# A change to a kernel

A Trainium2 kernel in raw Bass. Each change is traced through the code before it is run; then its result is given, and at the end why.

## The inputs

The reference program's inputs, by name, type and shape:

~~~text
L0_attn_x: float32 [16, 512, 256]
L0_attn_ln1_g: float32 [256]
L0_attn_ln1_b: float32 [256]
L0_attn_ln2_g: float32 [256]
L0_attn_ln2_b: float32 [256]
L0_attn_W_qkv: float32 [256, 768]
L0_attn_W_O: float32 [256, 256]
L0_attn_b_O: float32 [256]
L0_attn_W_ug: float32 [256, 384]
L0_attn_b_ug: float32 [384]
L0_attn_B_w: float32 [256, 128]
L0_attn_A: float32 [128]
L0_attn_C_w: float32 [128, 256]
L0_attn_mlp_W1: float32 [256, 1024]
L0_attn_mlp_b1: float32 [1024]
L0_attn_mlp_W2: float32 [1024, 256]
L0_attn_mlp_b2: float32 [256]
L0_ffn_gate_w: float32 [256, 8]
L0_ffn_dense_1_w: float32 [8, 1024, 256]
L0_ffn_dense_1_b: float32 [8, 1024]
L0_ffn_dense_2_w: float32 [8, 256, 512]
L0_ffn_dense_2_b: float32 [8, 256]
L0_c: float32 [16, 256]
L0_wmod: float32 [256, 1536]
~~~

## The kernel

This version passes the check below. Parts that the changes do not touch are left out, as marked.

~~~python
import math
from contextlib import ExitStack
import concourse.bass as bass
from concourse import mybir
ALU = mybir.AluOpType
ACT = mybir.ActivationFunctionType
AX = mybir.AxisListType
F32 = mybir.dt.float32
F16 = mybir.dt.float16
BF16 = mybir.dt.bfloat16
I32 = mybir.dt.int32
U32 = mybir.dt.uint32
P = 128
D = 256
KD = D // P
L = 512
TT = L // P
# ... lines 18 to 25 left out
E = 8
F = 512
FC = F // P
# ... lines 29 to 35 stand in the diff
BLANK = 3 * ROWS
class Counter:
    def __init__(self, sem, per):
        self.sem, self.per = sem, per
    def at(self, i, n):
        return max(i * self.per + n, 0) if isinstance(i, int) else i * self.per + n
# ... lines 42 to 44 left out
    def sb(self, name, shape, dt=F32):
        return self.ctx.enter_context(self.nc.sbuf_tensor(self.phase + name, shape, dt))
    def ps(self, name, shape, dt=F32):
        return self.ctx.enter_context(self.nc.psum_tensor(self.phase + name, shape, dt))
    def counter(self, name, per=1):
        return Counter(self.ctx.enter_context(self.nc.semaphore(self.phase + name)), per)
def wait_alone(eng, sem, value, passed):
    eng.wait_ge(sem, value).then_inc(passed.sem, 1)
def seed_inverse_root(dve, sig, i, n, var, v, y):
    dve.tensor_scalar(v, var, EPS, None, ALU.add).then_inc(sig.sem, 1)
    dve.wait_ge(sig.sem, sig.at(i, n + 1))
    dve.tensor_scalar(y.bitcast(I32), v.bitcast(I32), 1, None, ALU.logical_shift_right).then_inc(sig.sem, 1)
    dve.wait_ge(sig.sem, sig.at(i, n + 2))
    dve.tensor_scalar(y.bitcast(I32), y.bitcast(I32), -1.0, float(0x5F3759DF), ALU.mult, ALU.add
                      ).then_inc(sig.sem, 1)
def refine_inverse_root(pool, sig, i, n, v, y, a, passed):
    for _ in range(3):
        for op in (lambda: pool.tensor_tensor(a, y, y, ALU.mult),
                   lambda: pool.tensor_tensor(a, a, v, ALU.mult),
                   lambda: pool.tensor_scalar(a, a, -0.5, 1.5, ALU.mult, ALU.add),
                   lambda: pool.tensor_tensor(y, y, a, ALU.mult)):
            op().then_inc(sig.sem, 1)
            n += 1
            wait_alone(pool, sig.sem, sig.at(i, n), passed)
def inverse_root(dve, sig, i, var, v, y, a):
    n = 0
    steps = [lambda: dve.tensor_scalar(v, var, EPS, None, ALU.add),
             lambda: dve.tensor_scalar(y.bitcast(I32), v.bitcast(I32), 1, None, ALU.logical_shift_right),
             lambda: dve.tensor_scalar(y.bitcast(I32), y.bitcast(I32), -1.0, float(0x5F3759DF), ALU.mult, ALU.add),
             lambda: dve.tensor_scalar(v, v, -0.5, None, ALU.mult)]
    for _ in range(3):
        steps += [lambda: dve.tensor_tensor(a, y, y, ALU.mult),
                  lambda: dve.tensor_tensor(a, a, v, ALU.mult),
                  lambda: dve.scalar_tensor_tensor(out=y, in0=a, scalar=1.5, in1=y, op0=ALU.add, op1=ALU.mult)]
    for step in steps:
        step().then_inc(sig.sem, 1)
        n += 1
        dve.wait_ge(sig.sem, sig.at(i, n))
# ... lines 83 to 86 left out
class Startup:
    def __init__(self, nc, ctx, din, w, scratch, out, n_rows, banks):
        self.din, self.w, self.scratch, self.out, self.n_rows, self.pm = din, w, scratch, out, n_rows, banks
        self.NB = din["cT"].shape[2]
# ... lines 91 to 100 left out
        self.cT = m.sb("cT", [P, KD, self.NB])
        self.th = m.sb("th", [P, KD, self.NB])
        self.sc = m.sb("sc", [P, KD, self.NB])
        self.mod = m.sb("mod", [self.NB, 6 * D])
# ... lines 105 to 110 left out
        self.parts = m.sb("parts", [1, 3, 3, D], BF16)
# ... lines 112 to 126 stand in the diff
        self.made = m.counter("made")
# ... lines 128 to 136 left out
    def load_modulation(self, act):
        act.dma_start(self.cT[:], self.din["cT"]).then_inc(self.c_in.sem, 16)
        src = self.din["wmod"].rearrange("(k p) n -> p k n", p=P)
# ... lines 140 to 142 left out
    def load_job(self, sp, j):
        _, src, plus = self.jobs[j]
# ... lines 145 to 147 left out
    def load_vectors(self, sp):
        w, din = self.w, self.din
        for dst, src in ((w["g1"], din["ln1_g"]), (w["b1"], din["ln1_b"]), (w["bu"], din["b_u"]), (w["A"], din["A"]),
                         (w["g2"], din["ln2_g"]), (w["b2"], din["ln2_b"]), (w["mb1"], din["mlp_b1"])):
# ... lines 152 to 156 left out
        sp.dma_start(self.scratch["mod"][:, 0:2 * D], self.mod[:, 0:2 * D]).then_inc(self.mod_out.sem, 16)
    def store_rest(self, sp):
        sp.wait_ge(self.mod_sb.sem, 13)
        sp.dma_start(self.scratch["mod"][:, 2 * D:], self.mod[:, 2 * D:]).then_inc(self.mod_out.sem, 16)
# ... lines 161 to 169 left out
    def store_blanks(self, sp):
        sp.wait_ge(self.blanked.sem, 3)
        queue, out, xs = self.scratch["queue"], self.out, self.scratch["xs"]
        sp.dma_start(queue.rearrange("(p n) d -> p n d", n=BLANK), self.blank[0:queue.shape[0] // BLANK, :, :]
                     ).then_inc(self.blank_out.sem, 16)
        for dst, width in ((xs, 2 * D), (out, D)):
            sp.dma_start(dst[self.n_rows:self.n_rows + ROWS, :].rearrange("(r p) d -> p r d", p=P),
# ... lines 177 to 183 stand in the diff
            act.wait_ge(self.summed.sem, 1)
# ... lines 185 to 187 left out
    def low_part(self, eng, j, done):
        dst = self.jobs[j][0]
# ... lines 190 to 196 stand in the diff
                last = pe.matmul(self.pm[n][0:self.NB, :], self.sc[:, k, :], self.wmod[:, k, n * 512:(n + 1) * 512],
# ... lines 198 to 208 stand in the diff
    def raise_scale(self, dve, half, done):
        scale_ = self.mod[:, (3 * half + 1) * D:(3 * half + 2) * D]
        dve.wait_ge(self.mod_sb.sem, done)
        dve.tensor_scalar(scale_, scale_, 1.0, None, ALU.add).then_inc(self.mod_sb.sem, 1)
    def floor_gate(self, dve, half, done):
        gate_ = self.mod[:, (3 * half + 2) * D:(3 * half + 3) * D]
        dve.wait_ge(self.mod_sb.sem, done)
        dve.tensor_scalar(self.sgn[:], gate_, 0.0, 2.0, ALU.is_ge, ALU.mult).then_inc(self.mod_sb.sem, 1)
        dve.tensor_scalar(self.neg[:], gate_, -1.0, None, ALU.mult).then_inc(self.mod_sb.sem, 1)
        dve.wait_ge(self.mod_sb.sem, done + 2)
# ... lines 219 to 230 left out
    def add_drive(self, dve):
        src = self.stage[2]
# ... lines 233 to 251 left out
    def constants(self, pool):
        n = 0
        def step(ins):
            nonlocal n
            n += 1
            ins.then_inc(self.filled.sem, 1)
            pool.wait_ge(self.filled.sem, n)
        step(pool.memset(self.w["identf"][:], 1.0))
        step(pool.affine_select(out=self.w["identf"][:], in_=self.w["identf"][:], compare_op=ALU.is_equal, fill=0.0,
                                base=0, pattern=[[-1, P]], channel_multiplier=1))
# ... lines 262 to 288 left out
        step(pool.affine_select(out=self.w["pick"][:], in_=self.w["pick"][:], compare_op=ALU.is_equal, fill=0.0,
                                base=0, pattern=[[-1, 4], [0, P]], channel_multiplier=1))
        step(pool.memset(self.w["before"][:], 1.0))
        step(pool.affine_select(out=self.w["before"][:], in_=self.w["before"][:], compare_op=ALU.is_gt, fill=0.0,
                                base=0, pattern=[[1, P]], channel_multiplier=-1))
# ... lines 294 to 302 left out
        pool.sem_inc(self.made.sem, 1)
    def blanks(self, pool):
        pool.memset(self.zeros[:], 0.0).then_inc(self.blanked.sem, 1)
        pool.memset(self.blank[:], 0.0).then_inc(self.blanked.sem, 1)
# ... lines 307 to 325 stand in the diff
        xTh, xTl, V, mx = (w[n] for n in ("xTh", "xTl", "V", "mx"))
        Kt = m.sb("Kt", [P, 2, 2, L], F16)
        Kz = w["Kz"]
        drv = m.sb("drv", [P, L])
        st = m.sb("st", [P, L])
        sth = m.sb("sth", [P, L], F16)
        stl = m.sb("stl", [P, L], F16)
        prob = m.sb("prob", [P, 2, PAIRS * P])
        rden = m.sb("rden", [P, 2, KD, WIN])
        on = m.sb("on", [P, 2, KD, WIN])
# ... lines 336 to 342 stand in the diff
        pm = m.ps("pm", [P, 512])
        maxT = pm[:, 0:P // 2].bitcast(BF16)
        x_bank = k_bank = [sc[:, 0, :], sc[:, 1, :]]
        q_bank = [pj[:, 0, :], pj[:, 1, :]]
        drive_bank = sc[:, 2, :]
        v_bank = [sc[:, 3, :], pj[:, 0, :], pj[:, 1, :], pv[:]]
        gate_bank = [pj[:, 0, :], pj[:, 1, :]]
# ... lines 350 to 359 stand in the diff
        h_kept = m.counter("h_kept", 16)
        xT_mm = m.counter("xT_mm", 2)
# ... lines 362 to 391 left out
        gate_sb = m.counter("gate_sb", 2)
# ... lines 393 to 402 stand in the diff
        steps = range(NW + 3)
# ... lines 404 to 412 left out
        def _(sp):
# ... lines 414 to 416 left out
            def load_tile(b, t):
                sp.dma_start(x[:, t, :], din["x"][bass.ds(b, 1), t * P:(t + 1) * P, :].rearrange(
                    "a p d -> (a p) d")).then_inc(x_in.sem, 16)
# ... lines 420 to 425 stand in the diff
            def body(b, more):
                sp.wait_ge(k_lo.sem, k_lo.at(b, 2))
                for j in range(4):
                    r = slice(32 * j, 32 * j + 32)
# ... lines 430 to 432 left out
                sp.wait_ge(x1_sb.sem, x1_sb.at(b, 0))
# ... lines 434 to 440 left out
                for n, (part, t) in enumerate((("gate", 0), ("gate", 1), ("x", 0), ("gate", 2), ("x", 1), ("gate", 3),
# ... lines 442 to 446 left out
                    if part == "gate":
                        sp.dma_start(scratch["xs"][bass.ds(b * L + t * P, P), D:2 * D], gate
# ... lines 449 to 454 stand in the diff
                sp.dma_start(scratch["x1"][bass.ds(b, 1), :, :].rearrange("a (t p) d -> p (a t) d", p=P),
                             x1[:]).then_inc(x1_out.sem, 16)
# ... lines 457 to 468 left out
            body(0, True)
# ... lines 470 to 477 stand in the diff
        @block.tensor
        def _(pe):
            def transpose_x(b):
                pe.wait_ge(s_norm1.sem, s_norm1.at(b, 4))
                pe.wait_ge(maxed.sem, maxed.at(b, 0))
                for k in range(KD):
# ... lines 484 to 486 left out
                    last.then_inc(xT_mm.sem, 1)
# ... lines 488 to 655 left out
        def _(act):
            def affine(b):
                for k in range(KD):
                    act.wait_ge(xT_mm.sem, xT_mm.at(b, k + 1))
                    if k == 0:
                        act.wait_ge(xT_lo.sem, xT_lo.at(b, 0))
                    act.activation(xTf[:, k, :], x_bank[k], ACT.Identity, bias=w["b1"][:, k:k + 1],
                                   scale=w["g1"][:, k:k + 1]).then_inc(xT_f.sem, 1)
# ... lines 664 to 669 stand in the diff
                    act.copy(Kt[:, 0, c, :], k_bank[c]).then_inc(k_hi.sem, 1)
            def open_gates(b, u):
                act.wait_ge(gate_mm.sem, gate_mm.at(b, u + 1))
                if u == 0:
                    act.wait_ge(x1_sb.sem, x1_sb.at(b, 0))
                act.activation(mix[:, 2 * u:2 * u + 2, :].rearrange("p t d -> p (t d)"), gate_bank[u],
                               ACT.Tanh, scale=0.5).then_inc(gate_sb.sem, 1)
            def body(b, last):
# ... lines 678 to 691 left out
                for s in steps:
                    if 0 <= s - 1 < NW:
                        n = s - 1
                        act.wait_ge(k_scores.sem, k_scores.at(b, n + 1))
                        act.activation(prob[:, n % 2, :].rearrange("p (c j) -> p c j", c=2), sc[:, 2:4, :],
                                       ACT.Exp, scale=SCALE).then_inc(exped.sem, 1)
# ... lines 698 to 702 left out
                    if 0 <= s - 3 < NW:
# ... lines 704 to 709 stand in the diff
# ... lines 710 to 720 left out
# ... lines 721 to 735 stand in the diff
        def layer_norms(dve, b, part):
# ... lines 737 to 741 left out
            if part == 2:
                dve.wait_ge(xT_mm.sem, xT_mm.at(b, 0))
# ... lines 744 to 754 left out
        def _(dve):
# ... lines 756 to 760 left out
            def mix_tokens(b, t):
# ... lines 762 to 764 left out
                dve.scalar_tensor_tensor(out=mix[:, t, :], in0=mix[:, t, :], scalar=1.0, in1=out_bank[t][:, 0:D],
                                         op0=ALU.add, op1=ALU.mult).then_inc(gated.sem, 1)
# ... lines 767 to 770 left out
            def low_keys(b):
                for c in range(2):
                    dve.wait_ge(k_hi.sem, k_hi.at(b, c + 1))
# ... lines 774 to 779 stand in the diff
                for c in range(2):
                    dve.wait_ge(q_hi.sem, q_hi.at(b, 2 * c + 2))
                    for par in range(2):
                        dve.scalar_tensor_tensor(out=Ql[:, c, :, par, :], in0=by_window(q_bank[c]),
                                                 scalar=w["parity"][:, par:par + 1], in1=Qh[:, c, :, par, :],
                                                 op0=ALU.mult, op1=ALU.subtract).then_inc(q_lo.sem, 1)
                if not last:
                    layer_norms(dve, b + 1, 2)
                for s in steps:
# ... lines 789 to 799 left out
                    if 0 <= s - 3 < NW:
# ... lines 801 to 804 left out
                        if n > 1:
# ... lines 806 to 814 stand in the diff
                    if s == 0:
                        dve.wait_ge(drive_sb.sem, drive_sb.at(b, 1))
                        dve.wait_ge(st_lo.sem, st_lo.at(b, 0))
                        dve.tensor_tensor_scan(st[:], w["A"][:, 0:1].to_broadcast([P, L]), drv[:], 0.0, ALU.mult,
                                               ALU.add).then_inc(scanned.sem, 1)
# ... lines 820 to 825 left out
# ... lines 826 to 840 stand in the diff
                                      ALU.mult).then_inc(done.sem, 1)
# ... lines 842 to 845 left out
            dve.wait_ge(s_seed.sem, SEED)
# ... lines 847 to 854 left out
            for n, (i, op) in enumerate(((1, ALU.mult), (0, ALU.add))):
                src = nrm if i == 1 else h
# ... lines 857 to 861 left out
            dve.wait_ge(s_seed.sem, 2 * SEED)
# ... lines 863 to 871 left out
# ... lines 872 to 879 stand in the diff
                pool.tensor_tensor(h[:], nrm[:], shsc[:, 1:2, :].to_broadcast([P, TT, D]), ALU.mult
                                   ).then_inc(s_h.sem, 1)
                pool.wait_ge(s_h.sem, s_h.at(b, 1))
                pool.tensor_tensor(h[:], h[:], shsc[:, 0:1, :].to_broadcast([P, TT, D]), ALU.add
                                   ).then_inc(s_h.sem, 1)
            def body(b, last):
                if not last:
                    inverse_deviation(b + 1, 0)
# ... lines 888 to 905 stand in the diff
            start.constants(pool)
# ... lines 907 to 915 stand in the diff
HB = 4
POOLED = (0, 1, 2, 3)
def mlp(nc, din, w, x_w, scratch, out, NB, keep, capacity):
# ... lines 919 to 933 stand in the diff
        hd = [m.sb(n, [P, FMC, L], F16) for n in ("hidh", "hidl")]
        stage = m.sb("stage", [P, PIECE])
        piece = expert_pieces(din, x_w, stage)
        x2 = m.sb("x2", [P, TT, D])
        h2 = m.sb("h2", [P, TT, D])
# ... lines 939 to 957 left out
# ... lines 958 to 970 stand in the diff
# ... lines 971 to 980 left out
        s_h2 = m.counter("s_h2", TT)
# ... lines 982 to 1004 left out
        def half(ap, t):
            return ap[:, t % 2, 0:D]
        def rows_of(ap, b):
            return ap[bass.ds(b, 1), :, :].rearrange("a (t p) d -> p (a t) d", p=P)
        def token_rows(ap, b, lo, hi):
# ... lines 1010 to 1021 stand in the diff
                sp.wait_ge(x2_sb.sem, x2_sb.at(b, 0))
                sp.dma_start(xb[:], rows_of(scratch["x1"], b)).then_inc(xb_in.sem, 16)
                sp.dma_start(x[:], rows_of(din["x"], b)).then_inc(xb_in.sem, 16)
                sp.dma_start(ga[:], scratch["mod"][bass.ds(b, 1), 2 * D:3 * D].rearrange("a (i d) -> a i d", i=1)
                             .to_broadcast([P, 1, D])).then_inc(xb_in.sem, 16)
# ... lines 1027 to 1040 stand in the diff
                                            w["identf"][:])
                    last.then_inc(xT_mm.sem, 1)
# ... lines 1043 to 1111 left out
        def _(act):
# ... lines 1113 to 1117 left out
            def x_parts(b):
                for k in range(KD):
                    act.wait_ge(xT_mm.sem, xT_mm.at(b, k + 1))
                    act.activation(xTf[:, k, :], pj[:, k, :], ACT.Identity, bias=w["b2"][:, k:k + 1],
                                   scale=w["g2"][:, k:k + 1]).then_inc(xT_f.sem, 1)
# ... lines 1123 to 1168 left out
            act.wait_ge(x2_out.sem, 16 * NB)
# ... lines 1170 to 1214 stand in the diff
                dve.wait_ge(row_out.sem, row_out.at(a, 0))
                dve.wait_ge(hT_mm.sem, hT_mm.at(a, 0))
                dve.tensor_copy(rows[:, :, 0, :], h2[:]).then_inc(row_hi.sem, 1)
                dve.wait_ge(row_hi.sem, row_hi.at(a, 1))
                dve.tensor_tensor(rows[:, :, 1, :], h2[:], rows[:, :, 0, :], ALU.subtract).then_inc(row_lo.sem, 1)
            def choose(a):
                n = 0
                def step(ins, wait=True):
                    nonlocal n
                    ins.then_inc(route.sem, 1)
                    n += 1
                    if wait:
                        wait_alone(dve, route.sem, route.at(a, n), dve_passed)
# ... lines 1228 to 1240 left out
            def place(a):
# ... lines 1242 to 1261 left out
                for k, sign in ((0, 0.5), (1, -0.5)):
                    dve.tensor_scalar(entry[:, :, k, 1], gap[:], sign, 0.5, ALU.mult, ALU.add).then_inc(route.sem, 1)
                dve.wait_ge(counted.sem, counted.at(a, 1))
                dve.tensor_scalar(ids[:], ids[:], float(L), None, ALU.add).then_inc(counted.sem, 1)
# ... lines 1266 to 1271 left out
            def add_x1(b, t):
                if t == 0:
                    dve.wait_ge(xb_in.sem, xb_in.at(b, 48))
# ... lines 1275 to 1290 stand in the diff
                        dve.tensor_tensor(hd[1][:, c, :], hid[:, c % HB, :], hd[0][:, c, :], ALU.subtract
                                          ).then_inc(hid_lo.sem, 1)
                if behind >= 1:
# ... lines 1294 to 1303 left out
                if behind >= 2:
                    choose(b - 2)
                add_x1(b, 3)
                for n, (_, area, places) in enumerate(piece(b)):
# ... lines 1308 to 1321 stand in the diff
            for a in (NB - 2, NB - 1):
# ... lines 1323 to 1325 left out
        def _(pool):
            def send(a):
                wait_alone(pool, counted.sem, counted.at(a, 1), pool_passed)
                wait_alone(pool, route.sem, route.at(a, 20), pool_passed)
# ... lines 1330 to 1362 left out
def plan(nc, keep, capacity, n_tiles):
    with ExitStack() as ctx:
# ... lines 1365 to 1368 left out
        tile, ex, before, first = (row(n, n_tiles) for n in ("tile", "ex", "before", "first"))
# ... lines 1370 to 1404 left out
                lambda: dve.tensor_copy(keep["tiles"][:, 0, :], ex[:]),
                lambda: dve.tensor_copy(keep["tiles"][:, 1, :], first[:]),
# ... lines 1407 to 1410 left out
    half = FC // 2
# ... lines 1412 to 1451 left out
def experts(nc, w, x, keep, scratch, out, capacity, n_tiles):
# ... lines 1453 to 1458 left out
    with ExitStack() as ctx:
# ... lines 1460 to 1472 left out
        py = m.ps("py", [P, 2, 512])
# ... lines 1474 to 1483 left out
        passed = m.counter("passed")
# ... lines 1485 to 1499 left out
            return eng.value_load(keep["tiles"][0:1, 0, bass.ds(tile, 1)], min_val=0, max_val=E - 1)
        def row_of(eng, tile):
            return eng.value_load(keep["tiles"][0:1, 1, bass.ds(tile, 1)], min_val=0, max_val=last_row)
# ... lines 1503 to 1596 left out
        def _(dve):
            def body(tile, i, s):
# ... lines 1599 to 1608 left out
                def low(q):
# ... lines 1610 to 1670 left out
def program(nc, din, out, scratch, NB):
    capacity = NB * L + ROWS
    with ExitStack() as ctx:
        m = Memory(nc, ctx, "w_")
        w = {}
        keep = {"base": m.sb("base", [P, E]), "tiles": m.sb("tiles", [1, 2, n_tiles(NB)], I32)}
        def const(name, shape, dt=F32):
# ... lines 1678 to 1683 left out
        with ExitStack() as dense:
# ... lines 1685 to 1687 left out
            const("before", [P, P], BF16)
# ... lines 1689 to 1694 stand in the diff
                m = Memory(nc, mixer_only, "w_")
# ... lines 1696 to 1710 left out
                for name in ("xTh", "xTl"):
                    const(name, [P, KD, WIN + L], F16)
# ... lines 1713 to 1719 stand in the diff
                 "b1": m.sb("b1", [P, E, 2 * FC]), "b2": m.sb("b2", [P, E, D])}
            mlp(nc, din, w, x, scratch, out, NB, keep, capacity)
            plan(nc, keep, capacity, n_tiles(NB))
            expert_weights(nc, din, x, NB)
# ... lines 1724 to 1728 left out
    NB = a["x"].shape[0]
# ... lines 1730 to 1746 left out
def build(nc, arrays):
    NB = arrays["x"].shape[0]
    capacity = NB * L + ROWS
    din = {n: nc.dram_tensor(f"in_{n}", v.shape, mybir.dt.from_np(v.dtype), kind="ExternalInput").ap()
           for n, v in arrays.items()}
    out = nc.dram_tensor("out", (NB * L + ROWS, D), F32, kind="ExternalOutput").ap()
# ... lines 1753 to 1759 stand in the diff
# ... lines 1760 to 1764 left out
    NB = arrays["x"].shape[0]
# ... lines 1766 to 1768 left out
~~~

## The check

Each version is built for the chip and then run in the instruction-level simulator with its race detector on. The run must end, and the outputs must be finite and agree with the reference within bounds. A version can fail by a data race, a semaphore race, a deadlock, NaN or inf, wrong values, a read of memory that it has not written, or a refusal by the build. The simulator fills memory that was never written with NaN and refuses most reads of bytes that still belong to an earlier tile.

## Change 1, to the kernel above

~~~diff
--- before.py
+++ after.py
@@ -29,7 +29,7 @@
 EPS = 1e-5
 MASKED = -1e30
 SCALE = DH ** -0.5
-SEED, NEWTON = 3, 12
+SEED, NEWTON, SHIFT = 3, 12, 2
 ROOT = 13
 PIECE = 2 * F + FC // 2 * D
 ROWS = 256
@@ -112,15 +112,13 @@
         self.c_in = m.counter("c_in")
         self.b_in = m.counter("b_in")
         self.v_in = m.counter("v_in")
-        self.tanh_c = m.counter("tanh_c")
-        self.silu_c = m.counter("silu_c")
+        self.c_made = m.counter("c_made")
         self.mod_mm = m.counter("mod_mm")
         self.mod_sb = m.counter("mod_sb")
         self.mod_out = m.counter("mod_out")
         self.summed = m.counter("summed")
         self.high = m.counter("high")
         self.low = m.counter("low")
-        self.low_late = m.counter("low_late")
         self.grouped = m.counter("grouped")
         self.shaped = m.counter("shaped")
         self.filled = m.counter("filled")
@@ -177,7 +175,7 @@
                          self.zeros[:, :, 0:width]).then_inc(self.blank_out.sem, 16)
     def tanh(self, act):
         act.wait_ge(self.c_in.sem, 16)
-        act.activation(self.th[:], self.cT[:], ACT.Tanh, scale=0.5).then_inc(self.tanh_c.sem, 1)
+        act.activation(self.th[:], self.cT[:], ACT.Tanh, scale=0.5).then_inc(self.c_made.sem, 1)
     def high_part(self, act, j):
         dst, _, plus = self.jobs[j]
         if plus is not None:
@@ -190,7 +188,7 @@
         eng.wait_ge(self.high.sem, j + 1)
         eng.tensor_tensor(dst[1][:], self.stage[j][:], dst[0][:], ALU.subtract).then_inc(done.sem, 1)
     def modulation(self, pe):
-        pe.wait_ge(self.silu_c.sem, 2)
+        pe.wait_ge(self.c_made.sem, 3)
         for n in range(3):
             pe.wait_ge(self.mod_in[n].sem, 16)
             for k in range(KD):
@@ -198,11 +196,11 @@
                                  start=(k == 0), stop=(k == KD - 1))
             last.then_inc(self.mod_mm.sem, 1)
     def silu(self, dve):
-        dve.wait_ge(self.tanh_c.sem, 1)
+        dve.wait_ge(self.c_made.sem, 1)
         dve.scalar_tensor_tensor(out=self.sc[:], in0=self.th[:], scalar=1.0, in1=self.cT[:], op0=ALU.add,
-                                 op1=ALU.mult).then_inc(self.silu_c.sem, 1)
-        dve.wait_ge(self.silu_c.sem, 1)
-        dve.tensor_scalar(self.sc[:], self.sc[:], 0.5, None, ALU.mult).then_inc(self.silu_c.sem, 1)
+                                 op1=ALU.mult).then_inc(self.c_made.sem, 1)
+        dve.wait_ge(self.c_made.sem, 2)
+        dve.tensor_scalar(self.sc[:], self.sc[:], 0.5, None, ALU.mult).then_inc(self.c_made.sem, 1)
     def copy_modulation(self, dve, n):
         dve.wait_ge(self.mod_mm.sem, n + 1)
         dve.tensor_copy(self.mod[:, n * 512:(n + 1) * 512], self.pm[n][0:self.NB, :]).then_inc(self.mod_sb.sem, 1)
@@ -307,19 +305,20 @@
         pool.wait_ge(self.blanked.sem, 2)
         pool.iota(self.blank[:, :, 0:1].bitcast(I32), pattern=[[0, BLANK // ROWS], [1, ROWS]], base=self.n_rows,
                   channel_multiplier=0).then_inc(self.blanked.sem, 1)
-def mixer(nc, din, w, scratch, out, NB):
+def mixer(nc, din, w, keep, scratch, out, NB):
     with ExitStack() as ctx:
         m = Memory(nc, ctx, "mixer_")
         x = m.sb("x", [P, TT, D])
         shsc = m.sb("shsc", [P, 2, D])
-        nrm = m.sb("nrm", [P, TT, D])
+        nrm, x1 = keep["nrm"], keep["x1"]
         h = m.sb("h", [P, TT, D])
         hres = m.sb("hres", [P, TT, D])
-        stats = m.sb("stats", [P, TT, 6])
-        mv = m.sb("mv", [P, TT, 2])
-        ve = m.sb("ve", [P, TT])
-        rs = m.sb("rs", [P, TT])
-        nt = m.sb("nt", [P, TT])
+        stats = m.sb("stats", [P, 2 * TT, 6])
+        mv = m.sb("mv", [P, 2 * TT, 2])
+        ve = m.sb("ve", [P, 2 * TT])
+        rs = m.sb("rs", [P, 2 * TT])
+        nt = m.sb("nt", [P, 2 * TT])
+        off = m.sb("off", [P, TT])
         xTf = m.sb("xTf", [P, KD, L])
         Qh = m.sb("Qh", [P, 2, NW, 2, WIN], F16)
         Ql = m.sb("Ql", [P, 2, NW, 2, WIN], F16)
@@ -336,7 +335,6 @@
         oTh = m.sb("oTh", [P, 2, L], F16)
         oTl = m.sb("oTl", [P, 2, L], F16)
         mix = m.sb("mix", [P, TT, D])
-        x1 = m.sb("x1", [P, TT, D])
         sc = m.ps("sc", [P, 4, 512])
         pj = m.ps("pj", [P, 2, 512])
         pv = m.ps("pv", [P, 512])
@@ -350,10 +348,12 @@
         out_bank = [pm[:], sc[:, 2, :], sc[:, 3, :], pv[:]]
         x_in = m.counter("x_in", 16 * TT + 16)
         dve_passed, pool_passed = m.counter("dve_passed"), m.counter("pool_passed")
-        s_stats = m.counter("s_stats", 8)
-        s_aggr = m.counter("s_aggr", 8)
+        s_moments = m.counter("s_moments", 16)
+        x1_moments = m.counter("x1_moments", 8)
+        n1_sb = m.counter("n1_sb", TT)
+        n1_out, x1_out, n1_in = keep["n1_out"], keep["x1_out"], keep["n1_in"]
         s_seed = m.counter("s_seed", 2 * SEED)
-        s_rstd = m.counter("s_rstd", 2 * NEWTON)
+        s_rstd = m.counter("s_rstd", 2 * NEWTON + SHIFT)
         s_norm0 = m.counter("s_norm0", 4)
         s_h = m.counter("s_h", 2)
         s_norm1 = m.counter("s_norm1", 4)
@@ -393,10 +393,8 @@
         gated = m.counter("gated", TT)
         mixed = m.counter("mixed", TT)
         x1_sb = m.counter("x1_sb", TT)
-        x1_out = m.counter("x1_out", 16)
         gate_out = m.counter("gate_out", 16 * TT)
         h_first = m.counter("h_first")
-        root_first = m.counter("root_first")
         start = Startup(nc, ctx, din, w, scratch, out, NB * L, [pm[:], pv[:], sc[:, 3, :]])
         block = ctx.enter_context(nc.Block(no_gpsimd_drain=True))
         pvT = [bank[:, 0:2 * KD * WIN].rearrange("p (v g q) -> p v g q", v=2, g=KD) for bank in (pv, pj[:, 1, :])]
@@ -420,6 +418,9 @@
             def load_x(b):
                 for t in range(TT):
                     load_tile(b, t)
+            def store_n1(b, t):
+                sp.dma_start(scratch["n1"][bass.ds(b, 1), t * P:(t + 2) * P, :].rearrange("a (t p) d -> p (a t) d", p=P),
+                             x1[:, t:t + 2, :]).then_inc(n1_out.sem, 16)
             def load_modulation(b):
                 row = scratch["mod"][bass.ds(b, 1), 0:2 * D].rearrange("a (i d) -> a i d", i=2)
                 sp.dma_start(shsc[:], row.to_broadcast([P, 2, D])).then_inc(x_in.sem, 16)
@@ -449,6 +450,9 @@
                                      ).then_inc(gate_out.sem, 16)
                     elif more:
                         load_tile(b + 2, t)
+                    if n > 5 and not (isinstance(b, int) and b == 0):
+                        sp.wait_ge(n1_sb.sem, n1_sb.at(b - 1, 2 * n - 10))
+                        store_n1(b - 1, 2 * n - 12)
                 if more:
                     load_modulation(b + 2)
                 sp.wait_ge(x1_sb.sem, x1_sb.at(b, TT))
@@ -470,8 +474,10 @@
             with sp.Fori(1, NB - 2) as b:
                 body(b, True)
             body(NB - 2, False)
+            sp.wait_ge(xT_mm.sem, 2 * NB)
+            sp.wait_ge(n1_out.sem, n1_out.at(NB - 2, 0))
+            sp.dma_start(nrm[:], scratch["n1"][0, :, :].rearrange("(t p) d -> p t d", p=P)).then_inc(n1_in.sem, 16)
             body(NB - 1, False)
-            sp.wait_ge(x1_out.sem, 16 * NB)
             sp.wait_ge(start.blank_out.sem, 48)
             sp.wait_ge(start.v_in.sem, 16 * 7)
             sp.wait_ge(gate_out.sem, 16 * TT * NB)
@@ -664,6 +670,13 @@
                 for k in range(KD):
                     act.wait_ge(xT_f.sem, xT_f.at(b, k + 1))
                     act.copy(xTh[:, k, WIN:], xTf[:, k, :]).then_inc(xT_hi.sem, 1)
+            def normalize_x1(b, tiles):
+                done = (NB, NEWTON) if isinstance(b, int) and b == NB - 2 else (b + 2, 2 * NEWTON)
+                act.wait_ge(s_rstd.sem, s_rstd.at(done[0], done[1] + SHIFT))
+                act.wait_ge(x1_out.sem, x1_out.at(b + 1, 0))
+                for t in tiles:
+                    act.activation(x1[:, t, :], x1[:, t, :], ACT.Identity, bias=off[:, t:t + 1],
+                                   scale=rs[:, TT + t:TT + t + 1]).then_inc(n1_sb.sem, 1)
             def high_keys(b):
                 for c in range(2):
                     act.wait_ge(k_mm.sem, k_mm.at(b, c + 1))
@@ -704,6 +717,8 @@
                         n = s - 3
                         act.wait_ge(o_norm.sem, o_norm.at(b, n + 1))
                         act.copy(oTh[:, :, WIN * n:WIN * n + WIN], on[:, n % 2, :, :]).then_inc(oT_hi.sem, 1)
+                    if s in (6, 7) and not (isinstance(b, int) and b == 0):
+                        normalize_x1(b - 1, (2 * s - 12, 2 * s - 11))
                     if s == NW + 1 and not last:
                         affine(b + 1)
                 if not last:
@@ -721,15 +736,30 @@
             loop(act, body)
         def moments(dve, b, src, tiles):
             for t in tiles:
-                dve.bn_stats(stats[:, t, :], src[:, t, :]).then_inc(s_stats.sem, 1)
+                dve.bn_stats(stats[:, t, :], src[:, t, :]).then_inc(s_moments.sem, 1)
+        def columns_of(b, half):
+            return slice(TT if isinstance(b, int) and b == NB else 0,
+                         2 * TT if half == 1 and not (isinstance(b, int) and b < 2) else TT)
         def aggregate(dve, b, half):
-            wait_alone(dve, s_stats.sem, s_stats.at(b, 4 * half + 4), dve_passed)
+            if not (isinstance(b, int) and b == NB):
+                wait_alone(dve, s_moments.sem, s_moments.at(b, 8 * half + 4), dve_passed)
+                for t in range(TT):
+                    dve.bn_aggr(mv[:, t, :], stats[:, t, :]).then_inc(s_moments.sem, 1)
+                dve.wait_ge(s_moments.sem, s_moments.at(b, 8 * half + 8))
+            cols = columns_of(b, half)
+            if cols.stop > TT:
+                dve.wait_ge(x1_moments.sem, x1_moments.at(b - 1, 0))
+            seed_inverse_root(dve, s_seed, b, 0 if isinstance(b, int) and b == NB else SEED * half, mv[:, cols, 1], ve[:, cols], rs[:, cols])
+        def x1_stats(dve, b):
+            dve.wait_ge(x1_sb.sem, x1_sb.at(b + 1, 0))
             for t in range(TT):
-                dve.bn_aggr(mv[:, t, :], stats[:, t, :]).then_inc(s_aggr.sem, 1)
-            dve.wait_ge(s_aggr.sem, s_aggr.at(b, 4 * half + 4))
-            seed_inverse_root(dve, s_seed, b, SEED * half, mv[:, :, 1], ve[:], rs[:])
+                dve.bn_stats(stats[:, TT + t, :], x1[:, t, :]).then_inc(x1_moments.sem, 1)
+        def x1_mean(dve, b):
+            wait_alone(dve, x1_moments.sem, x1_moments.at(b, 4), dve_passed)
+            for t in range(TT):
+                dve.bn_aggr(mv[:, TT + t, :], stats[:, TT + t, :]).then_inc(x1_moments.sem, 1)
         def normalize(dve, b, src, half, done):
-            dve.wait_ge(s_rstd.sem, s_rstd.at(b, NEWTON * (half + 1)))
+            dve.wait_ge(s_rstd.sem, s_rstd.at(b, NEWTON + half * (NEWTON + SHIFT)))
             for t in range(TT):
                 dve.tensor_scalar(nrm[:, t, :], src[:, t, :], mv[:, t, 0:1], rs[:, t:t + 1], ALU.subtract,
                                   ALU.mult).then_inc(done.sem, 1)
@@ -774,6 +804,7 @@
                     dve.tensor_tensor(Kt[:, 1, c, :], k_bank[c], Kt[:, 0, c, :], ALU.subtract
                                       ).then_inc(k_lo.sem, 1)
             def body(b, last):
+                first = isinstance(b, int) and b == 0
                 if not last:
                     layer_norms(dve, b + 1, 0)
                     layer_norms(dve, b + 1, 1)
@@ -806,9 +837,16 @@
                             dve.wait_ge(oT_lo.sem, oT_lo.at(b, n - 1))
                         dve.tensor_tensor(on[:, n % 2, :, :], pvT[n % 2][:, 0, :, :], rden[:, n % 2, :, :],
                                           ALU.mult).then_inc(o_norm.sem, 1)
+                    if not first:
+                        if s == 1:
+                            x1_stats(dve, b - 1)
+                        if s == 2:
+                            x1_mean(dve, b - 1)
                     if not last:
                         for part in NORMS.get(s, ()):
                             layer_norms(dve, b + 1, part)
+                    elif s == 3:
+                        aggregate(dve, NB, 1)
                     if s < NW:
                         dve.wait_ge(maxT_mm.sem, maxT_mm.at(b, s + 1))
                         dve.tensor_copy(w["shift"][:, s % 2, :], maxT).then_inc(maxT_sb.sem, 1)
@@ -826,15 +864,16 @@
                 if not last:
                     low_keys(b + 1)
             def refine(half):
-                n = 10 * half
-                for step in [lambda: dve.tensor_scalar(ve[:], ve[:], -0.5, None, ALU.mult)] + 3 * [
-                        lambda: dve.tensor_tensor(nt[:], rs[:], rs[:], ALU.mult),
-                        lambda: dve.tensor_tensor(nt[:], nt[:], ve[:], ALU.mult),
-                        lambda: dve.scalar_tensor_tensor(out=rs[:], in0=nt[:], scalar=1.5, in1=rs[:], op0=ALU.add,
+                n = NEWTON * half
+                for step in [lambda: dve.tensor_scalar(ve[:, 0:TT], ve[:, 0:TT], -0.5, None, ALU.mult)] + 3 * [
+                        lambda: dve.tensor_tensor(nt[:, 0:TT], rs[:, 0:TT], rs[:, 0:TT], ALU.mult),
+                        lambda: dve.tensor_tensor(nt[:, 0:TT], nt[:, 0:TT], ve[:, 0:TT], ALU.mult),
+                        lambda: dve.scalar_tensor_tensor(out=rs[:, 0:TT], in0=nt[:, 0:TT], scalar=1.5, in1=rs[:, 0:TT], op0=ALU.add,
                                                          op1=ALU.mult)]:
-                    step().then_inc(root_first.sem, 1)
+                    step().then_inc(s_rstd.sem, 1)
                     n += 1
-                    dve.wait_ge(root_first.sem, n)
+                    dve.wait_ge(s_rstd.sem, n)
+                dve.sem_inc(s_rstd.sem, NEWTON + (SHIFT if half else 0) - 10)
             def normalize_first(src, done):
                 for t in range(TT):
                     dve.tensor_scalar(nrm[:, t, :], src[:, t, :], mv[:, t, 0:1], rs[:, t:t + 1], ALU.subtract,
@@ -872,8 +911,17 @@
         @block.gpsimd
         def _(pool):
             def inverse_deviation(b, half):
-                pool.wait_ge(s_seed.sem, s_seed.at(b, SEED * (half + 1)))
-                refine_inverse_root(pool, s_rstd, b, NEWTON * half, ve[:], rs[:], nt[:], pool_passed)
+                done = 0 if isinstance(b, int) and b == NB else half
+                pool.wait_ge(s_seed.sem, s_seed.at(b, SEED * (done + 1)))
+                cols = columns_of(b, half)
+                refine_inverse_root(pool, s_rstd, b, NEWTON * done, ve[:, cols], rs[:, cols], nt[:, cols], pool_passed)
+                if cols.stop > TT:
+                    n = NEWTON * (done + 1)
+                    pool.tensor_tensor(off[:], mv[:, TT:, 0], rs[:, TT:], ALU.mult).then_inc(s_rstd.sem, 1)
+                    wait_alone(pool, s_rstd.sem, s_rstd.at(b, n + 1), pool_passed)
+                    pool.tensor_scalar(off[:], off[:], -1.0, None, ALU.mult).then_inc(s_rstd.sem, 1)
+                elif half == 1:
+                    pool.sem_inc(s_rstd.sem, SHIFT)
             def modulate(b):
                 pool.wait_ge(s_norm0.sem, s_norm0.at(b, 4))
                 pool.wait_ge(h_kept.sem, h_kept.at(b, 0))
@@ -888,18 +936,17 @@
                     modulate(b + 1)
                 pool.wait_ge(st_hi.sem, st_hi.at(b, 1))
                 pool.tensor_tensor(stl[:], st[:], sth[:], ALU.subtract).then_inc(st_lo.sem, 1)
-                if not last:
-                    inverse_deviation(b + 1, 1)
-                else:
+                inverse_deviation(NB if last else b + 1, 1)
+                if last:
                     for j in range(6, 9):
-                        start.low_part(pool, j, start.low_late)
+                        start.low_part(pool, j, start.low)
                 for n in range(NW):
                     tok = slice(WIN * n, WIN * n + WIN)
                     pool.wait_ge(oT_hi.sem, oT_hi.at(b, n + 1))
                     pool.tensor_tensor(oTl[:, :, tok], on[:, n % 2, :, :], oTh[:, :, tok], ALU.subtract
                                        ).then_inc(oT_lo.sem, 1)
                 pool.wait_ge(h_kept.sem, h_kept.at(b, 16))
-                pool.wait_ge(x1_out.sem, x1_out.at(b, 0))
+                pool.wait_ge(n1_out.sem, n1_out.at(b, 0))
                 for t in range(TT):
                     pool.wait_ge(mixed.sem, mixed.at(b, t + 1))
                     pool.tensor_tensor(x1[:, t, :], mix[:, t, :], hres[:, t, :], ALU.add).then_inc(x1_sb.sem, 1)
@@ -907,9 +954,8 @@
             start.split_rows(pool)
             start.blanks(pool)
             pool.wait_ge(h_first.sem, 8)
-            pool.wait_ge(root_first.sem, 20)
+            pool.wait_ge(s_rstd.sem, 2 * NEWTON + SHIFT)
             pool.sem_inc(s_h.sem, 2)
-            pool.sem_inc(s_rstd.sem, 2 * NEWTON)
             loop(pool, body)
 ROUTE = 20
 GATE_TOP = 9.0 / (1.0 + math.exp(-1.702 * 9.0))
@@ -919,15 +965,14 @@
     assert NB <= 2 * E
     with ExitStack() as ctx:
         m = Memory(nc, ctx, "mlp_")
-        xa = m.sb("xa", [P, TT, D])
         xb = m.sb("xb", [P, TT, D])
         x = m.sb("x", [P, TT, D])
         ga = m.sb("ga", [P, 1, D])
         shsc = m.sb("shsc", [P, 2, D])
-        nrm = m.sb("nrm", [P, TT, D])
-        stats = m.sb("stats", [P, 2, TT, 6])
-        mv = m.sb("mv", [P, 2, TT, 2])
-        ve, rs, nt = (m.sb(n, [P, 2, TT]) for n in ("ve", "rs", "nt"))
+        nrm, x1 = keep["nrm"], keep["x1"]
+        stats = m.sb("stats", [P, TT, 6])
+        mv = m.sb("mv", [P, TT, 2])
+        ve, rs, nt = (m.sb(n, [P, TT]) for n in ("ve", "rs", "nt"))
         xTf = m.sb("xTf", [P, KD, L])
         xT = [m.sb(n, [P, KD, L], F16) for n in ("xTh", "xTl")]
         hid = m.sb("hid", [P, HB, L])
@@ -958,13 +1003,12 @@
         pg = m.ps("pg", [P, 512])
         pp = m.ps("pp", [P, 512])
         base = keep["base"]
-        xa_in = m.counter("xa_in", 16)
+        n1_in, n1_out, x1_out = keep["n1_in"], keep["n1_out"], keep["x1_out"]
         xb_in = m.counter("xb_in", 48)
         sh_in = m.counter("sh_in", 16)
         dve_passed, pool_passed = m.counter("dve_passed"), m.counter("pool_passed")
-        s_stats, s_aggr = m.counter("s_stats", 4), m.counter("s_aggr", 4)
         root = m.counter("root", ROOT)
-        s_norm = m.counter("s_norm", 4)
+        last_norm = m.counter("last_norm")
         t_stats, t_aggr = m.counter("t_stats", 4), m.counter("t_aggr", 4)
         t_norm = m.counter("t_norm", 4)
         xT_mm, xT_f = m.counter("xT_mm", 2), m.counter("xT_f", 2)
@@ -1010,12 +1054,16 @@
             return ap[bass.ds(b * L, L), lo:hi].rearrange("(t p) d -> p t d", p=P)
         @block.sync
         def _(sp):
-            def load_x1(b):
-                sp.dma_start(xa[:], rows_of(scratch["x1"], b)).then_inc(xa_in.sem, 16)
             def body(b, behind, last):
+                if behind == 1:
+                    sp.wait_ge(last_norm.sem, TT)
+                    for t in (0, 2):
+                        sp.dma_start(rows_of(scratch["n1"], NB - 1)[:, t:t + 2, :], x1[:, t:t + 2, :]
+                                     ).then_inc(n1_out.sem, 16)
+                    sp.wait_ge(n1_out.sem, n1_out.at(NB, 0))
                 if not last:
-                    sp.wait_ge(s_norm.sem, s_norm.at(b + 1, 0))
-                    load_x1(b + 1)
+                    sp.wait_ge(xT_mm.sem, xT_mm.at(b, 2))
+                    sp.dma_start(nrm[:], rows_of(scratch["n1"], b + 1)).then_inc(n1_in.sem, 16)
                 sp.wait_ge(piece_lo.sem, piece_lo.at(b, 0))
                 for src, area, _ in piece(b):
                     sp.dma_start(area, src).then_inc(piece_in.sem, 16)
@@ -1027,14 +1075,14 @@
                 sp.wait_ge(s_h2.sem, s_h2.at(b, 0))
                 sp.dma_start(shsc[:], scratch["mod"][bass.ds(b, 1), 3 * D:5 * D]
                              .rearrange("a (i d) -> a i d", i=2).to_broadcast([P, 2, D])).then_inc(sh_in.sem, 16)
-            load_x1(0)
+            sp.wait_ge(x1_out.sem, 16 * NB)
             loop(sp, body)
         @block.tensor
         def _(pe):
             def transpose_x(b):
                 for k in range(KD):
                     if k == 0:
-                        pe.wait_ge(s_norm.sem, s_norm.at(b, 4))
+                        pe.wait_ge(n1_in.sem, n1_in.at(b + 1, 0))
                         pe.wait_ge(hid_f.sem, hid_f.at(b, 0))
                     for t in range(TT):
                         last = pe.transpose(pj[:, k, t * P:(t + 1) * P], nrm[:, t, k * P:(k + 1) * P],
@@ -1170,45 +1218,34 @@
             act.wait_ge(row_out.sem, 16 * NB)
         @block.vector
         def _(dve):
-            def moments_x1(b):
-                dve.wait_ge(xa_in.sem, xa_in.at(b, 16))
+            def last_x1():
+                dve.wait_ge(x1_out.sem, 16 * NB)
                 for t in range(TT):
-                    dve.bn_stats(stats[:, 0, t, :], xa[:, t, :]).then_inc(s_stats.sem, 1)
+                    dve.bn_stats(stats[:, t, :], x1[:, t, :]).then_inc(t_stats.sem, 1)
+                deviations(0)
+                for t in range(TT):
+                    dve.tensor_scalar(x1[:, t, :], x1[:, t, :], mv[:, t, 0:1], rs[:, t:t + 1], ALU.subtract,
+                                      ALU.mult).then_inc(last_norm.sem, 1)
             def moments_x2(a):
                 for t in range(TT):
                     dve.wait_ge(x2_sb.sem, x2_sb.at(a, t + 1))
-                    dve.bn_stats(stats[:, 1, t, :], x2[:, t, :]).then_inc(t_stats.sem, 1)
-            def deviations(passed, of_x1, of_x2):
-                if of_x1 is not None:
-                    dve.wait_ge(s_norm.sem, s_norm.at(of_x1, 0))
-                    wait_alone(dve, s_stats.sem, s_stats.at(of_x1, 4), dve_passed)
-                    for t in range(TT):
-                        dve.bn_aggr(mv[:, 0, t, :], stats[:, 0, t, :]).then_inc(s_aggr.sem, 1)
-                if of_x2 is not None:
-                    dve.wait_ge(s_h2.sem, s_h2.at(of_x2, 0))
-                    wait_alone(dve, t_stats.sem, t_stats.at(of_x2, 4), dve_passed)
-                    for t in range(TT):
-                        dve.bn_aggr(mv[:, 1, t, :], stats[:, 1, t, :]).then_inc(t_aggr.sem, 1)
-                    dve.wait_ge(t_aggr.sem, t_aggr.at(of_x2, 4))
-                if of_x1 is not None:
-                    dve.wait_ge(s_aggr.sem, s_aggr.at(of_x1, 4))
-                k = slice(0 if of_x1 is not None else 1, 2 if of_x2 is not None else 1)
-                inverse_root(dve, root, passed, mv[:, k, :, 1], ve[:, k, :], rs[:, k, :], nt[:, k, :])
-            def norm_x1(b):
-                dve.wait_ge(xT_mm.sem, xT_mm.at(b, 0))
+                    dve.bn_stats(stats[:, t, :], x2[:, t, :]).then_inc(t_stats.sem, 1)
+            def deviations(passed):
+                wait_alone(dve, t_stats.sem, t_stats.at(passed, 4), dve_passed)
                 for t in range(TT):
-                    dve.tensor_scalar(nrm[:, t, :], xa[:, t, :], mv[:, 0, t, 0:1], rs[:, 0, t:t + 1], ALU.subtract,
-                                      ALU.mult).then_inc(s_norm.sem, 1)
+                    dve.bn_aggr(mv[:, t, :], stats[:, t, :]).then_inc(t_aggr.sem, 1)
+                dve.wait_ge(t_aggr.sem, t_aggr.at(passed, 4))
+                inverse_root(dve, root, passed, mv[:, :, 1], ve[:], rs[:], nt[:])
             def scale_x2(a):
                 dve.wait_ge(sh_in.sem, sh_in.at(a, 16))
                 dve.wait_ge(row_lo.sem, row_lo.at(a, 0))
                 for t in range(TT):
-                    dve.scalar_tensor_tensor(out=h2[:, t, :], in0=x2[:, t, :], scalar=mv[:, 1, t, 0:1],
+                    dve.scalar_tensor_tensor(out=h2[:, t, :], in0=x2[:, t, :], scalar=mv[:, t, 0:1],
                                              in1=shsc[:, 1, :], op0=ALU.subtract, op1=ALU.mult).then_inc(t_norm.sem, 1)
             def shift_x2(a):
                 for t in range(TT):
                     dve.wait_ge(t_norm.sem, t_norm.at(a, t + 1))
-                    dve.scalar_tensor_tensor(out=h2[:, t, :], in0=h2[:, t, :], scalar=rs[:, 1, t:t + 1],
+                    dve.scalar_tensor_tensor(out=h2[:, t, :], in0=h2[:, t, :], scalar=rs[:, t:t + 1],
                                              in1=shsc[:, 0, :], op0=ALU.mult, op1=ALU.add).then_inc(s_h2.sem, 1)
             def split_rows(a):
                 dve.wait_ge(s_h2.sem, s_h2.at(a, TT))
@@ -1275,16 +1312,14 @@
                 dve.wait_ge(out_mm.sem, out_mm.at(b, t + 1))
                 dve.tensor_tensor(xb[:, t, :], half(po, t), xb[:, t, :], ALU.add).then_inc(out_sb.sem, 1)
             def body(b, behind, last):
-                if not last:
-                    moments_x1(b + 1)
+                if behind == 0:
+                    last_x1()
                 if behind >= 3:
                     place(b - 3)
                 if behind >= 1:
                     moments_x2(b - 1)
-                if behind >= 1 or not last:
-                    deviations(b + 1, None if last else b + 1, b - 1 if behind >= 1 else None)
-                if not last:
-                    norm_x1(b + 1)
+                    dve.wait_ge(s_h2.sem, s_h2.at(b - 1, 0))
+                    deviations(b)
                 for c in range(FMC):
                     if c not in POOLED:
                         dve.wait_ge(hid_hi.sem, hid_hi.at(b, c + 1))
@@ -1308,14 +1343,12 @@
                     dve.wait_ge(piece_hi.sem, piece_hi.at(b, n + 1))
                     dve.tensor_tensor(places[1], area, places[0], ALU.subtract).then_inc(piece_lo.sem, 1)
             dve.wait_ge(ready.sem, 3)
-            moments_x1(0)
-            deviations(0, 0, None)
-            norm_x1(0)
             low_x(0)
             loop(dve, body)
             place(NB - 3)
             moments_x2(NB - 1)
-            deviations(NB + 1, None, NB - 1)
+            dve.wait_ge(s_h2.sem, s_h2.at(NB - 1, 0))
+            deviations(NB)
             scale_x2(NB - 1)
             shift_x2(NB - 1)
             split_rows(NB - 1)
@@ -1689,6 +1722,9 @@
             const("b23", [P, D], BF16)
             for name, k in (("g1", KD), ("b1", KD), ("g2", KD), ("b2", KD), ("mb1", FMC), ("bu", 1), ("A", 1)):
                 const(name, [P, k])
+            for name in ("nrm", "x1"):
+                keep[name] = m.sb(name, [P, TT, D])
+            keep.update(n1_in=m.counter("n1_in", 16), n1_out=m.counter("n1_out", 32), x1_out=m.counter("x1_out", 16))
             halves("w1", KD, FM)
             halves("w2", FMC, D)
             with ExitStack() as mixer_only:
@@ -1713,7 +1749,7 @@
                 const("Kz", [P, 2, 2, 2, WIN + L], F16)
                 const("V", [P, NW, PAIRS, 2, 2 * DH])
                 const("halfone", [P, 2, 2 * DH])
-                mixer(nc, din, w, scratch, out, NB)
+                mixer(nc, din, w, keep, scratch, out, NB)
             m = Memory(nc, dense, "x_")
             x = {"w1": [m.sb(f"w1{i}", [P, 2 * E, 2 * F], F16) for i in range(2)],
                  "w2": [m.sb(f"w2{i}", [P, 2 * E, FC // 2, D], F16) for i in range(2)],
@@ -1753,7 +1789,7 @@
     queue_rows = E * capacity + ROWS
     queue_rows += -queue_rows % BLANK
     scratch = {}
-    for name, shape, dt in (("mod", (NB, 6 * D), F32), ("x1", (NB, L, D), F32),
+    for name, shape, dt in (("mod", (NB, 6 * D), F32), ("x1", (NB, L, D), F32), ("n1", (NB, L, D), F32),
                             ("xs", (NB * L + ROWS, 2 * D), F32), ("queue", (queue_rows, 2), F32)):
         scratch[name] = nc.dram_tensor(f"scratch_{name}", shape, dt).ap()
     program(nc, din, out, scratch, NB)
~~~

### Trace

1. The hunks in order.
- Constants: SHIFT = 2.
- Startup: `tanh_c` and `silu_c` become `c_made`; `low_late` folds into `low`.
- Mixer tiles: `nrm` and `x1` come from `keep`; `stats`, `mv`, `ve`, `rs`, `nt` get 2*TT columns; `off` is new.
- Counters: `s_moments` (16), `x1_moments` (8), `n1_sb` (4), `s_rstd` per 26.
- SP: `store_n1`, and a prefetch of n1[0] into `nrm`.
- Act: `normalize_x1` writes x1 in place.
- DVE: `x1_stats`, `x1_mean`, `columns_of`, `refine` now on `s_rstd`.
- Pool: `inverse_deviation` with `off`; x1 writes gated by `n1_out`.
- mlp: `xa`, `s_stats`, `s_aggr`, `s_norm` removed; `last_x1`, `last_norm` added; PE waits `n1_in`.
- program/build: `keep` entries and scratch "n1".

2. `c_made`. Act raises it to 1 and DVE waits 1. The first silu op gives 2, DVE waits 2, the second gives 3, PE waits 3. Each increment needs the one before, so no wait can be met by another increment.

3. `low`. Pool adds 3 for j = 6..8 in its last body. The waits on `low` and the other callers are left out. The pool's late increments come after many waits on other engines. No printed line waits on `low`, so nothing is shown to be broken.

4. `s_rstd` at start. refine(0) counts 1..10, then `sem_inc` NEWTON-10 = 2 gives 12. refine(1) starts at n = 12, waits 13..22, then adds 12+2-10 = 4, giving 26. Pool waits 2*12+2 = 26. Every step is waited before the `sem_inc`, so the sequencer increment cannot run ahead of engine work.

5. `s_rstd` in the loop. For b=1, half 0 makes 12 and half 1 reaches 24. `columns_of(1,1)` stops at TT, so `sem_inc` 2 gives 26. For b=2 and up, `off` takes 25 and 26. For b=NB, done=0: twelve Newton steps and two for `off` make 14. Act asks `(NB, NEWTON)` + SHIFT = 14 for x1(NB-2), otherwise (b+2, 26). DVE's half-1 `normalize` asks 12+14 = 26. All agree.

6. `s_moments`: 4 stats, 4 aggr, 4, 4 = 16; waits 4, 8, 12, 16. `x1_moments`: stats to 4, aggr to 8. `aggregate(b+1,1)` waits `x1_moments.at(b,0)`, which is x1(b-1) finished. In the last body, `aggregate(NB,1)` waits 8(NB-1), met by `x1_mean(NB-2)` at s=2, before s=3. In other bodies the step is set by `NORMS`, which is left out; it must be at s≥2, and that is not printed.

7. Can DVE seed `rs[:, TT:]` while Act still reads it? In body b+1 DVE first waits `x1_sb.at(b+1, 0)`. Pool wrote x1(b) only after `n1_out.at(b,0)`, and those stores waited for `n1_sb` of b-1. Act's reads are therefore over. The same chain protects `off`. For `mv[:, TT:]`, DVE rewrites it after `s_rstd` 26, which covers Pool's read.

8. x1 in place. Its raw bytes have two readers. The DMA is covered by Act's `x1_out.at(b+1, 0)`. `bn_stats` is covered by `s_rstd`, whose seed waited for `x1_moments`. Pool overwrites only after both n1 stores. In SP, n=6 waits `n1_sb.at(b-1,2)` and stores tiles 0,1; n=7 waits 4 and stores tiles 2,3. That is 32 per batch, as `n1_out` says.

9. Is there a cycle? In body b, SP waits at n=6 for Act's s=6. Act needs `x1_out` of b-1, stored at the end of SP's body b-1, and `s_rstd`, fed by DVE near s=3 and Pool after `st_lo`. Pool's body b-1 ends with x1(b-1), needing n1(b-2) from Act's body b-1. DVE's wait at s=1 goes backward in b as well. Pool in the last body waits for the seed before `oT_lo`, while DVE first needs `oT_lo.at(b,n-1)` above zero in a body at n=2, s=5. No cycle closes.

10. Do s=6 and 7 exist? The steps are `range(NW + 3)`. NW*WIN = 512, and the bank view 2*KD*WIN fits 512 floats for WIN ≤ 128. The definition is left out. Key tiles of P rows over `WIN + L` suggest WIN=64, NW=8, so steps 0..10.

11. Prefetch of n1[0]. SP waits `xT_mm` 2*NB, so all transposes of `nrm` are done; Pool's norm0 read came before norm1 was written. `n1_out.at(NB-2,0)` has only those stores in flight, so the shared semaphore is exact. DVE writes `nrm` no more in the last body. PE performs that last transpose as part of work for b+1, which needs nothing of SP's last body in printed lines.

12. mlp reads. PE waits `n1_in` 16(b+1), with the first 16 from the mixer. SP loads n1[b+1] after `xT_mm.at(b,2)`. At b=1, n1[NB-1] is stored: 32(NB-1)+32 = 32NB, waited before the load. n1[NB-2] is covered because x1(NB-1) needed `n1_out.at(NB-1,0)`. Raw x1 in DRAM is read after `x1_out` 16*NB at SP's start, which replaces the removed mixer wait.

13. `last_x1`. `t_stats` 4, `t_aggr` 4, `root` 13; later `deviations(b)` asks 4b+4, and the final one 4(NB+1). Counts agree, `ROOT` included. `inverse_root` waits after every step, so `rs` is ready as pointer scalar.

14. DVE reads `mv`, `rs` for `last_norm` in body 0, and `deviations(1)` rewrites them. The printed wait `s_h2.at(0,0)` is zero. Is the overwrite ordered? DVE first passes `t_stats.at(1,4)`, raised by `bn_stats` issued after the `last_norm` ops. The Trainium skill's PSUM page calls the VectorE queue strict FIFO, and its VectorE page says the next op starts after the pipe drains. An earlier read is therefore over once a later op has completed. This rests on engine order, the weakest closure found.

15. Operands: Act bias `off` and scale `rs` are [P,1] fp32 in SBUF; Pool touches SBUF only. Space: `nrm` and `x1` leave the mixer and enter `keep` at equal size; the mixer grows by about 0.2 KiB. mlp loses `xa` and `nrm`, 8 KiB, against 8 KiB kept. First writers: `nrm` by DVE, `x1` by Pool, and columns TT: of `mv` by `x1_mean` before their first read at b=2.

16. Weighing: no fault stands. The riskiest new access is Act's in-place x1 write, closed by `act.wait_ge(x1_out.sem, x1_out.at(b + 1, 0))` with the `s_rstd` wait. Residual risk lies in `NORMS`, the unseen waits on `low`, and step 14. The forecast is a pass.

Verdict before the run: it passes the check (chance of passing: 77 in 100).

### Result

The version passed the check. It also gave the right result on a Trainium2 chip.

## Why change 1 passed

A near version read memory that it had not written, or went out of bounds:

~~~text
RuntimeError: Attempt to read data for sbuf tensor mixer_ve (id: 62) accessed memory that's partially uninitialized
~~~

From that version to this one:

~~~diff
--- before.py
+++ after.py
@@ -756,5 +756,5 @@
                 dve.bn_stats(stats[:, TT + t, :], x1[:, t, :]).then_inc(x1_moments.sem, 1)
         def x1_mean(dve, b):
-            dve.wait_ge(x1_moments.sem, x1_moments.at(b, 4))
+            wait_alone(dve, x1_moments.sem, x1_moments.at(b, 4), dve_passed)
             for t in range(TT):
                 dve.bn_aggr(mv[:, TT + t, :], stats[:, TT + t, :]).then_inc(x1_moments.sem, 1)
@@ -866,8 +866,8 @@
             def refine(half):
                 n = NEWTON * half
-                for step in [lambda: dve.tensor_scalar(ve[:], ve[:], -0.5, None, ALU.mult)] + 3 * [
-                        lambda: dve.tensor_tensor(nt[:], rs[:], rs[:], ALU.mult),
-                        lambda: dve.tensor_tensor(nt[:], nt[:], ve[:], ALU.mult),
-                        lambda: dve.scalar_tensor_tensor(out=rs[:], in0=nt[:], scalar=1.5, in1=rs[:], op0=ALU.add,
+                for step in [lambda: dve.tensor_scalar(ve[:, 0:TT], ve[:, 0:TT], -0.5, None, ALU.mult)] + 3 * [
+                        lambda: dve.tensor_tensor(nt[:, 0:TT], rs[:, 0:TT], rs[:, 0:TT], ALU.mult),
+                        lambda: dve.tensor_tensor(nt[:, 0:TT], nt[:, 0:TT], ve[:, 0:TT], ALU.mult),
+                        lambda: dve.scalar_tensor_tensor(out=rs[:, 0:TT], in0=nt[:, 0:TT], scalar=1.5, in1=rs[:, 0:TT], op0=ALU.add,
                                                          op1=ALU.mult)]:
                     step().then_inc(s_rstd.sem, 1)
@@ -1058,5 +1058,7 @@
                 if behind == 1:
                     sp.wait_ge(last_norm.sem, TT)
-                    sp.dma_start(rows_of(scratch["n1"], NB - 1), x1[:]).then_inc(n1_out.sem, 32)
+                    for t in (0, 2):
+                        sp.dma_start(rows_of(scratch["n1"], NB - 1)[:, t:t + 2, :], x1[:, t:t + 2, :]
+                                     ).then_inc(n1_out.sem, 16)
                     sp.wait_ge(n1_out.sem, n1_out.at(NB, 0))
                 if not last:
~~~

The easiest place to break was the startup refinement. The change widens `ve`, `rs` and `nt` to `[P, 2 * TT]`, 8 columns. `columns_of` returns `slice(0, TT)` for b = 0 and 1, because `half == 1 and not (isinstance(b, int) and b < 2)` is false there. The startup seeds therefore write 4 columns.

The passing version refines exactly those: `dve.tensor_scalar(ve[:, 0:TT], ve[:, 0:TT], -0.5, None, ALU.mult)`, with `rs` and `nt` cut the same way. The near version's first step read `ve[:]`, so columns 4 to 7 held no written data. The message names `mixer_ve` as "partially uninitialized", which fits that line. The deciding rule, that a VectorE read of never-written SBUF bytes is refused, comes from the check and the message. In the loop, Pool slices by the same `columns_of`, and columns from TT are first seeded for b = 2, after `x1_mean`.

The near version's other two differences, `wait_alone` in `x1_mean` and two stores of 16 instead of one of 32, are not what this message reports; each alone is not run.

The in-place x1 write also holds: `x1_out.at(b + 1, 0)` covers the raw store, and `n1_out.at(b, 0)` holds back Pool's next x1.

The trace in hindsight. Steps 5 and 15 came nearest to the deciding point: `columns_of(1,1)` stops at TT, and first writers were listed. Neither compared the startup refinement's operands with the seeded columns. Step 4 counted its semaphores only, and step 15 named `mv` but not `ve`.

Step 14 overstates: "the next op starts after the pipe drains". The VectorE page adds that a next op that is not held starts earlier, so the closure rests on queue order.

Step 10's NW=8 is a guess. Steps 3, 6 and 9 lean on left-out lines: the waits on `low`, `NORMS`, and parts of the loops. The pass settles these for the tested run. The recounted totals (26, 14, 16, 8, 32NB, 13, about 0.2 KiB) hold.

To carry over. When tiles are widened so that a second group of columns shares an operation, compare each whole-tile operand, in the startup code too, with the columns its seed has written by then.
